# A change to a kernel

A Trainium2 kernel in raw Bass. Each change is traced through the code before it is run; then its result is given, and at the end why.

## The inputs

From the reference program:

~~~python
kernel_name = 'mk_adj_preln_d1_adj_256_2d266e'
_drawn_inputs = setup_inputs
def setup_inputs(seed: int = 0):
    np.random.seed(seed)
    _w = jnp.asarray
    def _rec_inputs():
        import jax
        import jax.numpy as jnp
        _gk = jax.random.key(seed)
        x = -0.0002928 + 1 * jax.random.normal(jax.random.fold_in(_gk, 1), (32, 512, 256), jnp.float32)
        _w = (1.0 + jnp.arange(512, dtype=jnp.float32)) ** -0.5
        _w = _w / _w.mean()
        _pij = jnp.clip(0.0078125 * _w[:, None] * _w[None, :], 0.0, 1.0)
        _a = jax.random.uniform(jax.random.fold_in(_gk, 2), (32, 512, 512)) < _pij
        adj = _a.astype(jnp.int32)
        return x, adj
    x, adj = _rec_inputs()
    def _L0_gnn_setup():
        import jax, jax.numpy as jnp
        import numpy as np
        OUT = 256
        NUM_LAYERS = 3
        def _gru_cell(inp, h, w_ih, w_hh, b_ih, b_hh):
            gi = inp @ w_ih.T + b_ih
            gh = h @ w_hh.T + b_hh
            i_r, i_z, i_n = jnp.split(gi, 3, axis=-1)
            h_r, h_z, h_n = jnp.split(gh, 3, axis=-1)
            r = jax.nn.sigmoid(i_r + h_r)
            z = jax.nn.sigmoid(i_z + h_z)
            n = jnp.tanh(i_n + r * h_n)
            return (1.0 - z) * n + z * h
        key = jax.random.key(seed)
        ks = jax.random.split(key, 8)
        B, N, D = (32, 512, 256)
        x = jax.random.normal(ks[0], (B, N, D), dtype=jnp.float32)
        adj = jax.random.randint(ks[1], (B, N, N), 0, 2, dtype=jnp.int32)
        s = 1.0 / np.sqrt(OUT)
        weight = jax.random.uniform(ks[2], (NUM_LAYERS, OUT, OUT), jnp.float32, -s, s)
        w_ih = jax.random.uniform(ks[3], (3 * OUT, OUT), jnp.float32, -s, s)
        w_hh = jax.random.uniform(ks[4], (3 * OUT, OUT), jnp.float32, -s, s)
        b_ih = jax.random.uniform(ks[5], (3 * OUT,), jnp.float32, -s, s)
        b_hh = jax.random.uniform(ks[6], (3 * OUT,), jnp.float32, -s, s)
        return {'x': x, 'adj': adj, 'weight': weight, 'w_ih': w_ih, 'w_hh': w_hh, 'b_ih': b_ih, 'b_hh': b_hh}
    _L0_gnn_all = _L0_gnn_setup()
    _L0_gnn_in = {k: v for k, v in _L0_gnn_all.items() if k in ('weight', 'w_ih', 'w_hh', 'b_ih', 'b_hh', )}
    del _L0_gnn_all
    return {
        "x": x,
        "adj": adj,
        "L0_gnn_weight": _L0_gnn_in["weight"],
        "L0_gnn_w_ih": _L0_gnn_in["w_ih"],
        "L0_gnn_w_hh": _L0_gnn_in["w_hh"],
        "L0_gnn_b_ih": _L0_gnn_in["b_ih"],
        "L0_gnn_b_hh": _L0_gnn_in["b_hh"],
    }
def setup_inputs(seed=0):
    import zlib
    import numpy as np
    out = dict(_drawn_inputs(seed))
    spreads = {}
    factors = {'L0_gnn_b_hh': 3.304}
    for name, (base, spread) in spreads.items():
        noise = np.random.default_rng([zlib.crc32(name.encode()), seed]).standard_normal(out[name].shape)
        drawn = base * np.exp(spread * noise) if base else spread * noise
        out[name] = jnp.asarray(drawn.astype(out[name].dtype))
    for name, factor in factors.items():
        out[name] = (out[name] * factor).astype(out[name].dtype)
    return out
~~~

## The kernel

This version passes the check below. Parts that the changes do not touch are left out, as marked.

~~~python
from contextlib import ExitStack
import concourse.bass as bass
from concourse import mybir
F32 = mybir.dt.float32
F16 = mybir.dt.float16
I32 = mybir.dt.int32
ALU = mybir.AluOpType
ACT = mybir.ActivationFunctionType
AX = mybir.AxisListType
P = 128
H_SCALE = 2.0 ** 3
AGG_SCALE = 2.0
W_SCALE = 2.0 ** 12
LN_EPS = 1e-5
WARM_UP = 40
POW2_BITS = 0x7F800000
def gnn_kernel(nc, x, adj, w_t, wih_t, whh_t, bih, bhh, out):
    B, N, D = x.shape
    LAYERS = w_t.shape[0]
    GATES = wih_t.shape[1]
    SC = N // P
    DC = D // P
    GC = GATES // P
    HN = N // 2
    FORMS = 4
    BLOCKS = 7
    G = 3
    PAIRS = B // 2
    ITEMS = 2 * LAYERS
    WCOLS = GATES // 2
    WPRODS = LAYERS * DC * 2
    PER_LAYER = DC * 2
    TURNS_PER_PAIR = 2 * LAYERS
    ctx = ExitStack()
    with ctx:
        def sb(name, shape, dt):
            return ctx.enter_context(nc.sbuf_tensor(name, shape, dt))
        def bank(name, shape, dt):
            return ctx.enter_context(nc.psum_tensor(name, shape, dt))
        def sem(name):
            return ctx.enter_context(nc.semaphore(name))
# ... lines 42 to 44 left out
        HALF = DC * HN
# ... lines 46 to 49 left out
        c22_sb = stage[:, spare + 2 * HALF:spare + 3 * HALF].rearrange("p (g t) -> p g t", g=DC)
# ... lines 51 to 53 left out
        wh_hi = sb("wh_hi", [P, BLOCKS, G, P], F16)
        wh_lo = sb("wh_lo", [P, BLOCKS, G, P], F16)
# ... lines 56 to 108 left out
        T1, T3, T2, T4 = range(FORMS)
# ... lines 110 to 114 left out
        a_ps = bank("a_ps", [P, DC, HN], F32)
        b_ps = bank("b_ps", [P, DC, HN], F32)
        p_ps = bank("p_ps", [P, DC, HN], F32)
        an_ps = bank("an_ps", [P, DC, HN], F32)
        bn_ps = bank("bn_ps", [P, DC, HN], F32)
        pn_ps = bank("pn_ps", [P, DC, HN], F32)
# ... lines 121 to 178 left out
        agg_lo_ready = sem("agg_lo_ready")
        ta_ready = [sem(f"ta_ready{k}") for k in range(FORMS)]
        ta_hi_ready = [sem(f"ta_hi_ready{k}") for k in range(FORMS)]
        ta_lo_ready = [sem(f"ta_lo_ready{k}") for k in range(FORMS)]
# ... lines 183 to 190 left out
        m1n_ready = sem("m1n_ready")
        m5_ready = sem("m5_ready")
        m5n_ready = sem("m5n_ready")
# ... lines 194 to 198 left out
        u2n_ready = sem("u2n_ready")
        u4_ready = sem("u4_ready")
        u4n_ready = sem("u4n_ready")
        u3_ready = sem("u3_ready")
        u3n_ready = sem("u3n_ready")
        c22_ready = sem("c22_ready")
        c22n_ready = sem("c22n_ready")
        rz11_ready = sem("rz11_ready")
        rz12_ready = sem("rz12_ready")
# ... lines 208 to 214 left out
        pre_ready = [[sem(f"pre_ready{j}{t}") for t in range(2)] for j in range(2)]
# ... lines 216 to 221 left out
        def graphs(p, m):
            return 2 * p + (m + 1)
        def loads(p):
            return 16 * p + 16
        def halves(p, q, j):
            return DC * ITEMS * p + (DC * q + j + 1)
        def items(p, q):
            return ITEMS * p + (q + 1)
        def cols(t):
            return slice(t * HN, (t + 1) * HN)
        def state(m, l, early):
            return hT[m] if l > 0 or early else h0T[m]
        def quarters(t):
            return t[:, :, :].rearrange("p c (k n) -> p (c k) n", n=HN)
        def raw(t, j, d):
            return t.rearrange("p c (g j i) -> p c g j i", g=G, i=P)[:, d, :, j, :]
        def raw_top(t, d):
            return t.rearrange("p c (g j i) -> p c g j i", g=G, i=P)[:, d, :, 0, :]
        def form_count(l, k):
            return k if l == 0 else FORMS + l
        def before(p, q):
            return (p, q - 1) if q > 0 else (p - 1, ITEMS - 1)
        def following(p, q):
            return (p, q + 1) if q < ITEMS - 1 else (p + 1, 0)
        def fin_turns(p):
            return 16 * 2 * (p + 1)
        def turns(p, l):
            return 16 * (TURNS_PER_PAIR * p + 2 * (l + 1))
        def product(n):
            l, c, g = n // PER_LAYER, n // 2 % DC, n % 2
            return l, c, slice(g * WCOLS, (g + 1) * WCOLS)
        def product_bank(n):
            return prod_ps[n % len(prod_ps)][:, 0:WCOLS]
        block = ctx.enter_context(nc.Block())
        @block.sync
        def _(sp):
            def graph(t, p, m):
                return t[bass.ds(2 * p + m, 1)].rearrange("b (c p) f -> (b p) c f", p=P)
            def load_adj(p, m):
                sp.dma_start(adj_in[m][:, :, :], graph(adj, p, m)).then_inc(adj_loaded[m], 16)
            def load_x(p, m):
                if p > 0:
                    sp.wait_ge(ln_centered, SC * graphs(p - 1, m))
                sp.dma_start(x_in[m][:, :, :], graph(x, p, m)).then_inc(x_loaded[m], 16)
            def store(p, m):
                sp.wait_ge(out_added, 2 * graphs(p, m))
                sp.dma_start(graph(out, p, m), x_out[m][:, :, :]).then_inc(stored[m], 16)
            def turn_h0(p, m, first=False):
                if not first:
                    sp.wait_ge(n12_ready, items(p - 1, ITEMS - 2 + m))
# ... lines 272 to 283 left out
            def turn_fin(p, m):
                for done, fin, tr in ((h_hi_ready, fin_hi[m], hT_hi[m][1]), (h_lo_ready, fin_lo[m], hT_lo[m][1])):
                    sp.wait_ge(done, items(p, ITEMS - 2 + m))
                    sp.dma_start_transpose(fin[:, :, :, :].rearrange("p d c i -> p (d c) i"),
                                           tr[:, :, :].rearrange("p d n -> p (d n)")).then_inc(fin_turned[m], 16)
            def load_xo(p, m, first):
                if not first:
                    sp.wait_ge(stored[m], loads(p - 1))
                sp.dma_start(x_out[m][:, :, :], graph(x, p, m)).then_inc(xo_loaded[m], 16)
            def pair(p, first=False, last=False):
                turn_h0(p, 1, first)
                if first:
# ... lines 296 to 343 left out
        def _(pool):
# ... lines 345 to 352 left out
            def rstd(p, m):
                pool.wait_ge(ln_eps_added, graphs(p, m))
                pool.tensor_tensor(ln_rstd[m][:, :], ln_ve[m][:, :], minus_half[:, :],
                                   ALU.pow).then_inc(ln_rstd_ready, 1)
            def sum_h0(p, m, first=False):
                if not first:
                    pool.wait_ge(h_new, items(p - 1, m))
                pool.wait_ge(turned[m], turns(p, 0))
                pool.tensor_tensor(state(m, 0, first)[:, :, :], hT_hi[m][0][:, :, :], hT_lo[m][0][:, :, :],
                                   ALU.add).then_inc(h0_summed, 1)
            def state_lo(p, q):
                l, m = q // 2, q % 2
                pool.wait_ge(h_hi_ready, items(p, q))
                pool.tensor_tensor(hT_lo[m][(l + 1) % 2][:, :, :], hT[m][:, :, :], hT_hi[m][(l + 1) % 2][:, :, :],
                                   ALU.subtract).then_inc(h_lo_ready, 1)
            def ta_low(p, q, k):
                pool.wait_ge(ta_hi_ready[k], items(p, q))
                pool.tensor_tensor(ta_lo[:, k, :], ta_sb[:, k, :], ta_hi[:, k, :],
                                   ALU.subtract).then_inc(ta_lo_ready[k], 1)
            def th13_low(p, q):
                pool.wait_ge(th13_hi_ready, items(p, q))
                pool.tensor_tensor(th_lo[:, 0:2, :], th_sb[:, 0:2, :], th_hi[:, 0:2, :],
                                   ALU.subtract).then_inc(th13_lo_ready, 1)
            def th24_low(p, q):
                pool.wait_ge(th24_hi_ready, items(p, q))
                pool.tensor_tensor(th_lo[:, 2:4, :], th_sb[:, 2:4, :], th_hi[:, 2:4, :],
                                   ALU.subtract).then_inc(th24_lo_ready, 1)
            def form_low(k):
                pool.wait_ge(form_hi_ready, k + 1)
                pool.tensor_tensor(wx_lo[:, 0, 3 + k, :, :], form_sb[:, k, :, :], wx_hi[:, 0, 3 + k, :, :],
                                   ALU.subtract).then_inc(form_lo_ready, 1)
            def formh_low(k):
                pool.wait_ge(formh_hi_ready, k + 1)
                pool.tensor_tensor(wh_lo[:, 3 + k, :, :], formh_sb[k], wh_hi[:, 3 + k, :, :],
                                   ALU.subtract).then_inc(formh_lo_ready, 1)
            def forms_low(l):
                pool.wait_ge(form_hi_ready, FORMS + l)
                pool.tensor_tensor(wx_lo[:, l, 3:3 + FORMS, :, :], form_sb[:, :, :, :], wx_hi[:, l, 3:3 + FORMS, :, :],
                                   ALU.subtract).then_inc(form_lo_ready, 1)
            def ln_lo(p, m):
                pool.wait_ge(ln_hi_ready, graphs(p, m))
                pool.tensor_tensor(nat_lo[m][:, :, :, :], ln_y[m][:, :, :, :], nat_hi[m][:, :, :, :],
                                   ALU.subtract).then_inc(ln_lo_ready, 1)
            def fin_sum(p, m):
                pool.wait_ge(fin_turned[m], fin_turns(p))
                pool.tensor_tensor(ln_y[m][:, :, :, :], fin_hi[m][:, :, :, :], fin_lo[m][:, :, :, :],
                                   ALU.add).then_inc(fin_summed, 1)
            def first_item():
                th24_low(0, 0)
                ta_low(0, 0, T1)
                ta_low(0, 0, T2)
                formh_low(2)
                form_low(2)
                ta_low(0, 0, T3)
                ln_lo(0, 1)
                formh_low(3)
# ... lines 409 to 412 left out
            def item(p, q, first, last):
                l, m = q // 2, q % 2
                th24_low(p, q)
                ta_low(p, q, T1)
                ta_low(p, q, T2)
                ta_low(p, q, T3)
                if q == 0:
                    sum_h0(p, 1)
                if q == ITEMS - 1 and not last:
                    sum_h0(p + 1, 0)
                state_lo(*before(p, q))
                ta_low(p, q, T4)
                if q < ITEMS - 1 or not last:
                    th13_low(*following(p, q))
                if q < 2 and not first:
                    fin_sum(p - 1, m)
                if l == LAYERS - 1 and not last:
                    ln_lo(p + 1, m)
                if q in (1 if first else 0, 3) and not last:
                    rstd(p + 1, q // 2)
                if first and q % 2 == 1 and l + 1 < LAYERS:
                    forms_low(l + 1)
                if q == ITEMS - 1 and last:
                    fin_sum(p, 0)
            def pair(p, first=False, last=False):
                for q in range(1 if first else 0, ITEMS):
                    item(p, q, first, last)
# ... lines 440 to 455 left out
        def _(act):
            def ln_center(p, m):
                act.wait_ge(ln_nb_ready, graphs(p, m))
                for c in range(SC):
                    act.activation(ln_y[m][:, :, c, :], x_in[m][:, c, :].rearrange("p (d i) -> p d i", i=P), ACT.Relu,
                                   bias=ln_nb[m][:, c:c + 1], scale=ln_rs[m][:, c:c + 1]).then_inc(ln_centered, 1)
            def ln_hi(p, m):
                act.wait_ge(ln_centered, SC * graphs(p, m))
                act.activation(nat_hi[m][:, :, :, :], ln_y[m][:, :, :, :], ACT.Copy).then_inc(ln_hi_ready, 1)
            def state_hi(p, q, first):
                l, m = q // 2, q % 2
                act.wait_ge(h_new, items(p, q))
                if l == 0 and not first:
                    act.wait_ge(fin_turned[m], fin_turns(p - 1))
                act.activation(hT_hi[m][(l + 1) % 2][:, :, :], hT[m][:, :, :], ACT.Copy).then_inc(h_hi_ready, 1)
            def ta_high(p, q, k):
                act.wait_ge(ta_ready[k], items(p, q))
                act.activation(ta_hi[:, k, :], ta_sb[:, k, :], ACT.Copy).then_inc(ta_hi_ready[k], 1)
            def th13_high(p, q):
                act.wait_ge(th13_ready, items(p, q))
                act.activation(th_hi[:, 0:2, :], th_sb[:, 0:2, :], ACT.Copy).then_inc(th13_hi_ready, 1)
            def th24_high(p, q):
                act.wait_ge(th4_ready, items(p, q))
                act.activation(th_hi[:, 2:4, :], th_sb[:, 2:4, :], ACT.Copy).then_inc(th24_hi_ready, 1)
            def r_gate(src, j, t):
                act.activation(r_sb[:, j, cols(t)], src[:, 0, :], ACT.Sigmoid, bias=bsum[:, j:j + 1],
                               scale=gate_unscale[:, 0:1]).then_inc(r_sig[j][t], 1)
            def z_gate(src, j, t):
                act.activation(z_sb[:, j, cols(t)], src[:, 1, :], ACT.Sigmoid, bias=bsum[:, DC + j:DC + j + 1],
                               scale=gate_unscale[:, 0:1]).then_inc(z_sig[j][t], 1)
            def tanh(j, part=slice(0, N)):
                act.activation(n_sb[:, j, part], pre_sb[:, j, part], ACT.Tanh,
                               bias=bih_sb[:, 2 * DC + j:2 * DC + j + 1],
                               scale=gate_unscale[:, 0:1]).then_inc(n_tanh, 1)
            def agg_high_first(p, q):
                act.wait_ge(agg_ready, halves(p, q, 0))
                act.activation(c12_sb[:, :], agg_ps[:, 0, HN:N], ACT.Copy,
                               scale=AGG_SCALE / H_SCALE).then_inc(c12_ready, 1)
                act.activation(agg_hi[:, 0, 0:HN], agg_ps[:, 0, 0:HN], ACT.Copy,
                               scale=AGG_SCALE / H_SCALE).then_inc(agg_hi_ready, 1)
            def agg_high_second(p, q):
                act.wait_ge(agg_ready, halves(p, q, 1))
                act.activation(agg_hi[:, 1, :], agg_ps[:, 1, :], ACT.Copy,
                               scale=AGG_SCALE / H_SCALE).then_inc(agg_hi_ready, 1)
            def copy_m1(p, q):
                act.wait_ge(m1_ready, items(p, q))
                act.activation(b_ps[:, :, :], a_ps[:, :, :], ACT.Copy).then_inc(m1_copied, 1)
            def copy_m1n(p, q):
                act.wait_ge(m1n_ready, items(p, q))
                act.activation(bn_ps[:, :, :], an_ps[:, :, :], ACT.Copy).then_inc(m1n_copied, 1)
            def copy_m5(p, q):
                act.wait_ge(m5_ready, items(p, q))
                act.activation(m5_sb, p_ps[:, :, :], ACT.Copy).then_inc(m5_copied, 1)
            def copy_m5n(p, q):
                act.wait_ge(m5n_ready, items(p, q))
                act.activation(m5n_sb, pn_ps[:, :, :], ACT.Copy).then_inc(m5n_copied, 1)
            def gates_second(p, q, last):
                act.wait_ge(c22_ready, items(p, q))
                r_gate(c22_sb, 1, 1)
                act.wait_ge(rz12_ready, items(p, q))
                z_gate(p_ps, 0, 1)
                r_gate(p_ps, 0, 1)
                if not last:
                    act.wait_ge(u3_ready, items(p, q))
                    act.wait_ge(u3n_ready, items(p, q))
                    th13_high(*following(p, q))
                z_gate(c22_sb, 1, 1)
                z_gate(a_ps, 0, 0)
                act.wait_ge(pre_ready[0][0], items(p, q))
                act.wait_ge(pre_ready[0][1], items(p, q))
                tanh(0)
            def first_item():
                agg_high_first(0, 0)
                th24_high(0, 0)
                ta_high(0, 0, T1)
                agg_high_second(0, 0)
                ta_high(0, 0, T2)
                act.wait_ge(b_covered, 2)
                copy_m1(0, 0)
                copy_m1n(0, 0)
                ln_center(0, 1)
                formh_high(2)
                form_high(2)
                copy_m5(0, 0)
                copy_m5n(0, 0)
                ta_high(0, 0, T3)
                ln_hi(0, 1)
                formh_high(3)
                form_high(3)
                ta_high(0, 0, T4)
                rawh_high_last()
                raw_high_last(0)
                act.wait_ge(rz11_ready, 1)
                r_gate(a_ps, 0, 0)
                gates_second(0, 0, False)
                act.activation(prod_sb[:, 1, :, :], prod_sb[:, 1, :, :], ACT.Copy,
                               scale=wx_scale[:, 0:1]).then_inc(wx_scaled, 1)
                act.wait_ge(wx_scaled, 2)
                raw_high_top(1)
                raw_high_last(1)
            def item(p, q, first, last):
                l, m = q // 2, q % 2
                ended = before(p, q)
                act.wait_ge(rz21_ready, items(*ended))
                r_gate(b_ps, 1, 0)
                agg_high_first(p, q)
                act.wait_ge(n21_ready, items(*ended))
                th24_high(p, q)
                ta_high(p, q, T1)
                agg_high_second(p, q)
                act.wait_ge(pre_ready[1][0], items(*ended))
                act.wait_ge(pre_ready[1][1], items(*ended))
                tanh(1)
                ta_high(p, q, T2)
                z_gate(b_ps, 1, 0)
                act.wait_ge(z_sig[1][0], items(*ended))
                copy_m1(p, q)
                copy_m1n(p, q)
                copy_m5(p, q)
                ta_high(p, q, T4)
                copy_m5n(p, q)
                ta_high(p, q, T3)
                if l == LAYERS - 1 and not last:
                    ln_hi(p + 1, m)
                state_hi(*ended, first)
                act.wait_ge(rz11_ready, items(p, q))
                r_gate(a_ps, 0, 0)
                if q in (3, 4) and not last:
                    ln_center(p + 1, q - 3)
                if first and q == 2:
                    raw_high_top(2)
                    raw_high_last(2)
                gates_second(p, q, last and q == ITEMS - 1)
                if first and q % 2 == 1 and l + 1 < LAYERS:
                    act.wait_ge(form_ready, FORMS * (l + 2))
                    act.activation(wx_hi[:, l + 1, 3:3 + FORMS, :, :], form_sb[:, :, :, :],
                                   ACT.Copy).then_inc(form_hi_ready, 1)
            def last_gates(p, q):
                act.wait_ge(pre_ready[1][1], items(p, q))
                tanh(1, cols(1))
                act.wait_ge(rz21_ready, items(p, q))
                r_gate(b_ps, 1, 0)
                z_gate(b_ps, 1, 0)
                act.wait_ge(pre_ready[1][0], items(p, q))
                tanh(1, cols(0))
            def pair(p, first=False, last=False):
                for q in range(1 if first else 0, ITEMS):
                    item(p, q, first, last)
            def raw_high_top(l):
                for d in range(DC):
                    act.activation(wx_hi[:, l, d, :, :], raw_top(prod_sb[:, l, :, :], d),
                                   ACT.Copy).then_inc(raw_hi_ready, 1)
            def raw_high_last(l):
                act.activation(wx_hi[:, l, 2, :, :], raw(prod_sb[:, l, :, :], 1, 1),
                               ACT.Copy).then_inc(raw_hi_ready, 1)
            def rawh_high_top():
                for d in range(DC):
                    act.activation(wh_hi[:, d, :, :], raw_top(whh_sb[:, :, :], d),
                                   ACT.Copy).then_inc(rawh_hi_ready, 1)
            def rawh_high_last():
                act.activation(wh_hi[:, 2, :, :], raw(whh_sb[:, :, :], 1, 1), ACT.Copy).then_inc(rawh_hi_ready, 1)
            def form_high(k):
                act.wait_ge(form_ready, k + 1)
                act.activation(wx_hi[:, 0, 3 + k, :, :], form_sb[:, k, :, :], ACT.Copy).then_inc(form_hi_ready, 1)
            def formh_high(k):
                act.wait_ge(formh_ready, k + 1)
                act.activation(wh_hi[:, 3 + k, :, :], formh_sb[k], ACT.Copy).then_inc(formh_hi_ready, 1)
            def copy_product(n):
                l, c, part = product(n)
# ... lines 625 to 632 left out
            ln_center(0, 0)
            ln_hi(0, 0)
            for n in range(5, 8):
                copy_product(n)
# ... lines 637 to 650 left out
            form_high(1)
            th13_high(0, 0)
            act.wait_ge(biases_ready, 2)
            first_item()
# ... lines 655 to 660 left out
        def _(dve):
            def ln_statistics(m):
                for c in range(SC):
                    dve.bn_stats(ln_st[m][:, c, :], x_in[m][:, c, :]).then_inc(ln_stats, 1)
            def ln_mean_var(m):
                for c in range(SC):
                    dve.bn_aggr(ln_mv[m][:, c, :], ln_st[m][:, c, :]).then_inc(ln_aggr, 1)
            def ln_eps(m):
                dve.tensor_scalar(ln_ve[m][:, :], ln_mv[m][:, :, 1], LN_EPS, None, ALU.add).then_inc(ln_eps_added, 1)
            def ln_scale(m):
                dve.tensor_scalar(ln_rs[m][:, :], ln_rstd[m][:, :], H_SCALE, None, ALU.mult).then_inc(ln_rs_ready, 1)
# ... lines 672 to 677 left out
            def make_mask(m):
                dve.tensor_scalar(mask[m][:, :, :], adj_in[m][:, :, :], 0.0, None,
                                  ALU.not_equal).then_inc(mask_ready, 1)
            def add_out(p, m):
                dve.wait_ge(xo_loaded[m], loads(p))
                dve.wait_ge(fin_summed, graphs(p, m))
                add_half(m, 0)
                add_half(m, 1)
            def add_half(m, d):
                part = x_out[m][:, :, d * P:(d + 1) * P]
                dve.scalar_tensor_tensor(out=part, in0=ln_y[m][:, d, :, :], scalar=1.0 / H_SCALE, in1=part,
                                         op0=ALU.mult, op1=ALU.add).then_inc(out_added, 1)
# ... lines 690 to 705 left out
            def th2_sum(p, q, early):
                dve.wait_ge(th13_ready, items(p, q))
                dve.tensor_tensor(th_sb[:, T2, :], quarters(state(q % 2, q // 2, early))[:, 3, :], th_sb[:, T1, :],
                                  ALU.subtract).then_inc(th2_ready, 1)
            def th4_sum(p, q, early):
                dve.wait_ge(th2_ready, items(p, q))
                dve.tensor_tensor(th_sb[:, T4, :], quarters(state(q % 2, q // 2, early))[:, 2, :], th_sb[:, T2, :],
                                  ALU.subtract).then_inc(th4_ready, 1)
            def ta_sum(p, q, k, src, scale, other, op):
                dve.scalar_tensor_tensor(out=ta_sb[:, k, :], in0=src, scalar=scale * AGG_SCALE / H_SCALE, in1=other,
                                         op0=ALU.mult, op1=op).then_inc(ta_ready[k], 1)
            def ta1_sum(p, q):
                dve.wait_ge(c12_ready, items(p, q))
                dve.wait_ge(agg_hi_ready, halves(p, q, 0))
                ta_sum(p, q, T1, agg_ps[:, 0, 0:HN], -1.0, c12_sb[:, :], ALU.add)
            def ta2_sum(p, q):
                dve.wait_ge(agg_hi_ready, halves(p, q, 1))
                dve.wait_ge(ta_ready[T1], items(p, q))
                ta_sum(p, q, T2, agg_ps[:, 1, HN:N], 1.0, ta_sb[:, T1, :], ALU.subtract)
            def ta3_sum(p, q):
                ta_sum(p, q, T3, agg_ps[:, 1, HN:N], 1.0, c12_sb[:, :], ALU.subtract)
            def ta4_sum(p, q):
                dve.wait_ge(ta_ready[T2], items(p, q))
                ta_sum(p, q, T4, agg_ps[:, 1, 0:HN], 1.0, ta_sb[:, T2, :], ALU.subtract)
            def low_agg(p, q, j):
                part = slice(0, HN) if j == 0 else slice(0, N)
                dve.scalar_tensor_tensor(out=agg_lo[:, j, part], in0=agg_ps[:, j, part], scalar=AGG_SCALE / H_SCALE,
                                         in1=agg_hi[:, j, part], op0=ALU.mult,
                                         op1=ALU.subtract).then_inc(agg_lo_ready, 1)
            def gate_n(p, q, j, t, src):
                dve.wait_ge(r_sig[j][t], items(p, q))
                dve.scalar_tensor_tensor(out=pre_sb[:, j, cols(t)], in0=src[:, 0, :], scalar=bhn[:, j:j + 1],
                                         in1=r_sb[:, j, cols(t)], op0=ALU.add, op1=ALU.mult).then_inc(gated[j][t], 1)
            def pre_n(p, q, j, t, src):
                dve.wait_ge(gated[j][t], items(p, q))
                dve.tensor_tensor(pre_sb[:, j, cols(t)], src[:, 1, :], pre_sb[:, j, cols(t)],
                                  ALU.add).then_inc(pre_ready[j][t], 1)
            def weigh(p, q, early):
                l, m = q // 2, q % 2
                dve.wait_ge(n_tanh, halves(p, q, DC - 1))
                dve.scalar_tensor_tensor(out=dif_sb[:, :, :], in0=n_sb[:, :, :], scalar=H_SCALE,
                                         in1=state(m, l, early)[:, :, :],
                                         op0=ALU.mult, op1=ALU.subtract).then_inc(dif_ready, 1)
                dve.wait_ge(z_sig[0][1], items(p, q))
                dve.wait_ge(z_sig[1][1], items(p, q))
                dve.wait_ge(z_sig[0][0], items(p, q))
                dve.wait_ge(z_sig[1][0], items(p, q))
                dve.wait_ge(dif_ready, items(p, q))
                dve.tensor_tensor(dif_sb[:, :, :], z_sb[:, :, :], dif_sb[:, :, :], ALU.mult).then_inc(zdif_ready, 1)
            def renew(p, q, early):
                l, m = q // 2, q % 2
                dve.wait_ge(zdif_ready, items(p, q))
                if l > 0:
                    dve.wait_ge(h_lo_ready, items(p, q - 2))
                elif not early:
                    dve.wait_ge(h_lo_ready, items(p - 1, ITEMS - 2 + m))
                dve.scalar_tensor_tensor(out=hT[m][:, :, :], in0=n_sb[:, :, :], scalar=H_SCALE, in1=dif_sb[:, :, :],
                                         op0=ALU.mult, op1=ALU.subtract).then_inc(h_new, 1)
            def last_update(n, t):
                p, q = PAIRS - 1, ITEMS - 1
                dve.wait_ge(n_tanh, halves(p, q, DC - 1) + n)
                dve.scalar_tensor_tensor(out=dif_sb[:, :, cols(t)], in0=n_sb[:, :, cols(t)], scalar=H_SCALE,
                                         in1=hT[1][:, :, cols(t)], op0=ALU.mult, op1=ALU.subtract).then_inc(dif_ready, 1)
# ... lines 769 to 776 left out
            def shared_sum(p, q):
                dve.wait_ge(u2_ready, items(p, q))
                dve.wait_ge(m5_copied, items(p, q))
                dve.tensor_tensor(p_ps[:, :, :], b_ps[:, :, :], m5_sb, ALU.add).then_inc(u4_ready, 1)
            def shared_sum_n(p, q):
                dve.wait_ge(u2n_ready, items(p, q))
                dve.wait_ge(m5n_copied, items(p, q))
                dve.tensor_tensor(pn_ps[:, :, :], bn_ps[:, :, :], m5n_sb, ALU.add).then_inc(u4n_ready, 1)
            def corner_sum(p, q):
                dve.wait_ge(u3_ready, items(p, q))
                dve.tensor_tensor(c22_sb, b_ps[:, :, :], m5_sb, ALU.add).then_inc(c22_ready, 1)
            def corner_sum_n(p, q):
                dve.wait_ge(u3n_ready, items(p, q))
                dve.tensor_tensor(c22n_sb[:, :, :], bn_ps[:, :, :], m5n_sb, ALU.add).then_inc(c22n_ready, 1)
            def first_item():
                raw_low_top(0)
# ... lines 793 to 795 left out
                low_agg(0, 0, 1)
                ta3_sum(0, 0)
                ta4_sum(0, 0)
                for k in (2, 3):
# ... lines 800 to 804 left out
                shared_sum_n(0, 0)
                dve.wait_ge(adj_loaded[1], 16)
                make_mask(1)
                rawh_low_last()
                raw_low_last(0)
                corner_sum(0, 0)
                corner_sum_n(0, 0)
                dve.wait_ge(formh_lo_ready, FORMS)
                dve.wait_ge(n11_ready, 1)
                gate_n(0, 0, 0, 0, an_ps)
                pre_n(0, 0, 0, 0, an_ps)
                dve.wait_ge(c22n_ready, 1)
                gate_n(0, 0, 1, 1, c22n_sb)
                pre_n(0, 0, 1, 1, c22n_sb)
                dve.wait_ge(n12_ready, 1)
                gate_n(0, 0, 0, 1, pn_ps)
                pre_n(0, 0, 0, 1, pn_ps)
                th13_sum(0, 1, True)
                dve.wait_ge(th24_lo_ready, 1)
                th2_sum(0, 1, True)
                th4_sum(0, 1, True)
            def item(p, q, first, last):
                l, m = q // 2, q % 2
                ended, coming = before(p, q), following(p, q)
                early = first and q < ITEMS - 1
                ahead = q in (1 if first else 0, 3) and not last
                offset = q in (2 if first else 1, 4) and not last
                g = q // 2
                dve.wait_ge(ta_lo_ready[T1], items(*ended))
                ta1_sum(p, q)
                dve.wait_ge(n21_ready, items(*ended))
                gate_n(*ended, 1, 0, bn_ps)
                pre_n(*ended, 1, 0, bn_ps)
                low_agg(p, q, 0)
                dve.wait_ge(ta_lo_ready[T2], items(*ended))
                ta2_sum(p, q)
                low_agg(p, q, 1)
                dve.wait_ge(ta_lo_ready[T4], items(*ended))
                ta4_sum(p, q)
                dve.wait_ge(ta_lo_ready[T3], items(*ended))
                ta3_sum(p, q)
                weigh(*ended, first)
                renew(*ended, first)
                shared_sum(p, q)
                if q < ITEMS - 1 or not last:
                    dve.wait_ge(th13_lo_ready, items(p, q))
                    th13_sum(*coming, early)
                shared_sum_n(p, q)
                dve.wait_ge(n11_ready, items(p, q))
                gate_n(p, q, 0, 0, an_ps)
                pre_n(p, q, 0, 0, an_ps)
                if offset:
                    ln_offset(p + 1, (q - 1) // 3 if not first else (q - 2) // 2)
                corner_sum(p, q)
                corner_sum_n(p, q)
                if q < ITEMS - 1 or not last:
                    dve.wait_ge(th24_lo_ready, items(p, q))
                    th2_sum(*coming, early)
                dve.wait_ge(c22n_ready, items(p, q))
                gate_n(p, q, 1, 1, c22n_sb)
                if q < ITEMS - 1 or not last:
                    th4_sum(*coming, early)
                if q in (1, 2) and not first:
                    dve.wait_ge(xo_loaded[q - 1], loads(p - 1))
                    dve.wait_ge(fin_summed, graphs(p - 1, q - 1))
                    add_half(q - 1, 0)
                pre_n(p, q, 1, 1, c22n_sb)
                if ahead:
                    dve.wait_ge(x_loaded[g], loads(p + 1))
                    ln_statistics(g)
                    dve.wait_ge(ln_stats, SC * graphs(p + 1, g))
                dve.wait_ge(n12_ready, items(p, q))
                gate_n(p, q, 0, 1, pn_ps)
                pre_n(p, q, 0, 1, pn_ps)
                if ahead:
                    ln_mean_var(g)
                    dve.wait_ge(ln_aggr, SC * graphs(p + 1, g))
                    ln_eps(g)
                if l == LAYERS - 1 and not last:
                    dve.wait_ge(adj_loaded[m], loads(p + 1))
                    make_mask(m)
                if q in (1, 2) and not first:
                    add_half(q - 1, 1)
                if first and q % 2 == 1 and l + 1 < LAYERS:
                    raw_low_top(l + 1)
                    raw_low_last(l + 1)
                    dve.wait_ge(form_lo_ready, form_count(l, FORMS))
                    for k in range(FORMS):
                        make_form(l + 1, k)
            def pair(p, first=False, last=False):
                for q in range(1 if first else 0, ITEMS):
                    item(p, q, first, last)
            def raw_low_top(l):
                for d in range(DC):
                    dve.wait_ge(raw_hi_ready, 3 * l + d + 1)
                    dve.tensor_tensor(wx_lo[:, l, d, :, :], raw_top(prod_sb[:, l, :, :], d), wx_hi[:, l, d, :, :],
                                      ALU.subtract).then_inc(raw_lo_ready, 1)
            def raw_low_last(l):
                dve.wait_ge(raw_hi_ready, 3 * l + 3)
                dve.tensor_tensor(wx_lo[:, l, 2, :, :], raw(prod_sb[:, l, :, :], 1, 1), wx_hi[:, l, 2, :, :],
                                  ALU.subtract).then_inc(raw_lo_ready, 1)
            def rawh_low_top():
                for d in range(DC):
                    dve.wait_ge(rawh_hi_ready, d + 1)
                    dve.tensor_tensor(wh_lo[:, d, :, :], raw_top(whh_sb[:, :, :], d), wh_hi[:, d, :, :],
                                      ALU.subtract).then_inc(rawh_lo_ready, 1)
            def rawh_low_last():
                dve.wait_ge(rawh_hi_ready, 3)
                dve.tensor_tensor(wh_lo[:, 2, :, :], raw(whh_sb[:, :, :], 1, 1), wh_hi[:, 2, :, :],
                                  ALU.subtract).then_inc(rawh_lo_ready, 1)
            def weight_sum(w, out, made, k):
                a, b, op = ((raw(w, 1, 0), raw(w, 1, 1), ALU.add), (out[0], raw(w, 0, 0), ALU.subtract),
                            (raw(w, 0, 0), raw(w, 1, 0), ALU.subtract), (raw(w, 0, 1), out[1], ALU.subtract))[k]
                return dve.tensor_tensor(out[k], a, b, op).then_inc(made, 1)
            def make_formh(k):
                if k in (1, 3):
                    dve.wait_ge(formh_ready, k)
                weight_sum(whh_sb[:, :, :], formh_sb, formh_ready, k)
            def make_form(l, k):
                if k in (1, 3):
                    dve.wait_ge(form_ready, FORMS * l + k)
                weight_sum(prod_sb[:, l, :, :], [form_sb[:, i, :, :] for i in range(FORMS)], form_ready, k)
            def first_mean(m):
                dve.wait_ge(ln_stats, SC * (m + 1))
                ln_mean_var(m)
                dve.wait_ge(ln_aggr, SC * (m + 1))
                ln_eps(m)
            def first_statistics(m):
                dve.wait_ge(x_loaded[m], 16)
                ln_statistics(m)
# ... lines 935 to 940 left out
            dve.wait_ge(w0_loaded, 16)
            dve.wait_ge(w_loaded, 16 * (LAYERS - 1))
            dve.tensor_reduce(wmax[:, 0:1], w_sb[:, :, :, :].rearrange("p a b c -> p (a b c)"), AX.X, ALU.max,
                              apply_absolute_value=True).then_inc(wmax_ready, 1)
# ... lines 945 to 1008 left out
            dve.wait_ge(n21_ready, items(PAIRS - 1, ITEMS - 1))
            gate_n(PAIRS - 1, ITEMS - 1, 1, 0, bn_ps)
            pre_n(PAIRS - 1, ITEMS - 1, 1, 0, bn_ps)
            last_update(1, 0)
            add_turned(PAIRS - 1, 1)
        @block.tensor
        def _(pe):
            def turn_out(m):
                for n, i in enumerate((1, 0)):
# ... lines 1018 to 1023 left out
                    last.then_inc(out_turned, 1)
            def weigh_block(dst, slots, gates, w_hi, w_lo, x_hi, x_lo, start=False):
                for s, g in zip(slots, gates):
                    pe.matmul(dst[:, s, :], w_hi[:, g, :], x_hi, start=start and s == slots[0], stop=False,
                              skip_group_check=True)
                    pe.matmul(dst[:, s, :], w_hi[:, g, :], x_lo, start=False, stop=False, skip_group_check=True)
                    last = pe.matmul(dst[:, s, :], w_lo[:, g, :], x_hi, start=False, stop=True, skip_group_check=True)
                return last
            def cover(dst):
                for c in range(SC):
                    at = dst[:, :, :].rearrange("p c t -> p (c t)")[:, c * P:(c + 1) * P]
                    mm = pe.matmul(at, ident_h[:, :], ident_h[:, :], start=c == 0, stop=True, skip_group_check=True)
                mm.then_inc(b_covered, 1)
            def item(p, q, first, last):
                l, m = q // 2, q % 2
                start = first and q == 0
                fresh = first and q % 2 == 0
                ended = before(p, q)
                t0, t1 = cols(0), cols(1)
                hh, hl = hT_hi[m][l % 2], hT_lo[m][l % 2]
                def rz(dst, w_hi, w_lo, k, x_hi, x_lo, begin=False):
                    return weigh_block(dst, (0, 1), (0, 1), w_hi[:, k, :, :], w_lo[:, k, :, :], x_hi, x_lo, begin)
                def cand_h(dst, k, x_hi, x_lo, begin=False):
                    return weigh_block(dst, (0,), (2,), wh_hi[:, k, :, :], wh_lo[:, k, :, :], x_hi, x_lo, begin)
                def cand_a(dst, k, x_hi, x_lo):
                    return weigh_block(dst, (1,), (2,), wxh[:, k, :, :], wxl[:, k, :, :], x_hi, x_lo)
                wxh, wxl = wx_hi[:, l, :, :, :], wx_lo[:, l, :, :, :]
                h11, h21, h22 = ((hh[:, d, t], hl[:, d, t]) for d, t in ((0, t0), (1, t0), (1, t1)))
                a11, a21, a22 = ((agg_hi[:, d, t], agg_lo[:, d, t]) for d, t in ((0, t0), (1, t0), (1, t1)))
                th = [(th_hi[:, k, :], th_lo[:, k, :]) for k in range(FORMS)]
                ta = [(ta_hi[:, k, :], ta_lo[:, k, :]) for k in range(FORMS)]
                A11, A12, A22, S1, S2, S3, S4 = range(BLOCKS)
                if l == 0:
                    pe.wait_ge(mask_ready, graphs(p, m))
# ... lines 1058 to 1061 left out
                for j in range(DC):
                    for c in range(SC):
                        pe.matmul(agg_ps[:, j, :], nat_hi[m][:, j, c, :], mask[m][:, c, :],
                                  start=c == 0, stop=False)
                        mm = pe.matmul(agg_ps[:, j, :], nat_lo[m][:, j, c, :], mask[m][:, c, :],
                                       start=False, stop=c == SC - 1)
                    mm.then_inc(agg_ready, 1)
                if l == 0:
                    pe.wait_ge(turned[m], turns(p, 0))
                if start:
                    pe.wait_ge(prod_copied, WPRODS)
                    cover(b_ps)
                    cover(bn_ps)
                    pe.wait_ge(rawh_lo_ready, 2)
                    rz(a_ps, wh_hi, wh_lo, A11, *h11, begin=True)
                    cand_h(an_ps, A11, *h11, begin=True)
                    pe.wait_ge(agg_lo_ready, 1)
                    pe.wait_ge(raw_lo_ready, 2)
                    rz(a_ps, wxh, wxl, A11, *a11).then_inc(m1_ready, 1)
                    cand_a(an_ps, A11, *a11).then_inc(m1n_ready, 1)
                    pe.wait_ge(th13_lo_ready, 1)
                    pe.wait_ge(formh_lo_ready, 1)
                    rz(p_ps, wh_hi, wh_lo, S1, *th[T1], begin=True)
                    cand_h(pn_ps, S1, *th[T1], begin=True)
                    pe.wait_ge(ta_lo_ready[T1], 1)
                    pe.wait_ge(form_lo_ready, 1)
                    rz(p_ps, wxh, wxl, S1, *ta[T1]).then_inc(m5_ready, 1)
                    cand_a(pn_ps, S1, *ta[T1]).then_inc(m5n_ready, 1)
                    pe.wait_ge(m1_copied, 1)
                    rz(a_ps, wh_hi, wh_lo, A12, *h21)
                    pe.wait_ge(th24_lo_ready, 1)
                    pe.wait_ge(formh_lo_ready, 2)
                else:
                    pe.wait_ge(r_sig[0][0], items(*ended))
                    pe.wait_ge(z_sig[0][0], items(*ended))
                    rz(a_ps, wh_hi, wh_lo, A11, *h11, begin=True)
                    pe.wait_ge(r_sig[0][1], items(*ended))
                    pe.wait_ge(z_sig[0][1], items(*ended))
                    pe.wait_ge(th13_lo_ready, items(p, q))
                    rz(p_ps, wh_hi, wh_lo, S1, *th[T1], begin=True)
                    pe.wait_ge(pre_ready[0][0], items(*ended))
                    cand_h(an_ps, A11, *h11, begin=True)
                    pe.wait_ge(agg_lo_ready, halves(p, q, 0))
                    if fresh:
                        pe.wait_ge(raw_lo_ready, 3 * l + 2)
                    rz(a_ps, wxh, wxl, A11, *a11).then_inc(m1_ready, 1)
                    pe.wait_ge(pre_ready[0][1], items(*ended))
                    cand_h(pn_ps, S1, *th[T1], begin=True)
                    pe.wait_ge(ta_lo_ready[T1], items(p, q))
                    if fresh:
                        pe.wait_ge(form_lo_ready, form_count(l, 1))
                    rz(p_ps, wxh, wxl, S1, *ta[T1]).then_inc(m5_ready, 1)
                    cand_a(an_ps, A11, *a11).then_inc(m1n_ready, 1)
                    pe.wait_ge(m1_copied, items(p, q))
                    rz(a_ps, wh_hi, wh_lo, A12, *h21)
                    cand_a(pn_ps, S1, *ta[T1]).then_inc(m5n_ready, 1)
                    pe.wait_ge(th24_lo_ready, items(p, q))
                rz(b_ps, wh_hi, wh_lo, S2, *th[T2])
                pe.wait_ge(m1n_copied, items(p, q))
                pe.wait_ge(ta_lo_ready[T2], items(p, q))
                if fresh:
                    pe.wait_ge(form_lo_ready, form_count(l, 2))
                cand_a(bn_ps, S2, *ta[T2])
                rz(b_ps, wxh, wxl, S2, *ta[T2]).then_inc(u2_ready, 1)
                cand_h(bn_ps, S2, *th[T2]).then_inc(u2n_ready, 1)
                cand_h(an_ps, A12, *h21)
                pe.wait_ge(agg_lo_ready, halves(p, q, 1))
                cand_a(an_ps, A12, *a21).then_inc(n11_ready, 1)
                rz(a_ps, wxh, wxl, A12, *a21).then_inc(rz11_ready, 1)
                pe.wait_ge(u4_ready, items(p, q))
                pe.wait_ge(ta_lo_ready[T3], items(p, q))
                if start:
                    pe.wait_ge(formh_lo_ready, 3)
                if fresh:
                    pe.wait_ge(form_lo_ready, form_count(l, 3))
                rz(b_ps, wh_hi, wh_lo, S3, *th[T3])
                rz(b_ps, wxh, wxl, S3, *ta[T3]).then_inc(u3_ready, 1)
                pe.wait_ge(u4n_ready, items(p, q))
                cand_h(bn_ps, S3, *th[T3])
                cand_a(bn_ps, S3, *ta[T3]).then_inc(u3n_ready, 1)
                if start:
                    pe.wait_ge(formh_lo_ready, 4)
                if fresh:
                    pe.wait_ge(form_lo_ready, form_count(l, 4))
                rz(p_ps, wh_hi, wh_lo, S4, *h22)
                rz(p_ps, wxh, wxl, S4, *a22).then_inc(rz12_ready, 1)
                cand_h(pn_ps, S4, *h22)
                cand_a(pn_ps, S4, *a22).then_inc(n12_ready, 1)
                pe.wait_ge(c22_ready, items(p, q))
                pe.wait_ge(ta_lo_ready[T4], items(p, q))
                if start:
                    pe.wait_ge(rawh_lo_ready, 3)
                if fresh:
                    pe.wait_ge(raw_lo_ready, 3 * l + 3)
                rz(b_ps, wh_hi, wh_lo, A22, *th[T4])
                rz(b_ps, wxh, wxl, A22, *ta[T4]).then_inc(rz21_ready, 1)
                pe.wait_ge(c22n_ready, items(p, q))
                cand_h(bn_ps, A22, *th[T4])
                cand_a(bn_ps, A22, *ta[T4]).then_inc(n21_ready, 1)
            def pair(p, first=False, last=False):
                for q in range(ITEMS):
                    item(p, q, first, last)
            pe.wait_ge(consts_ready, 2)
            for _ in range(WARM_UP):
                pe.matmul(an_ps[:, 0, 0:P], ident_h[:, :], ident_h[:, :], start=True, stop=True)
            pe.wait_ge(w0_loaded, 16)
            for n in range(WPRODS):
# ... lines 1169 to 1171 left out
                if n == PER_LAYER:
                    pe.wait_ge(w_loaded, 16 * (LAYERS - 1))
                if n >= len(prod_ps):
                    pe.wait_ge(prod_copied, n + 1 - len(prod_ps))
                for e in range(DC):
                    mm = pe.matmul(product_bank(n), w_sb[:, l, e, c * P:(c + 1) * P], wih_sb[:, e, part],
                                   start=e == 0, stop=e == DC - 1)
                mm.then_inc(prod_ready, 1)
                if n == 5:
                    pe.wait_ge(wmax_ready, 3)
# ... lines 1182 to 1190 left out
def kernel(x, adj, L0_gnn_weight, L0_gnn_w_ih, L0_gnn_w_hh, L0_gnn_b_ih, L0_gnn_b_hh):
# ... lines 1192 to 1202 left out
    }
    nc = bacc.Bacc("TRN2", target_bir_lowering=False, num_devices=1)
    args = [nc.dram_tensor(k, a.shape, mybir.dt.from_np(a.dtype), kind="ExternalInput").ap()
            for k, a in arrays.items()]
    args.append(nc.dram_tensor("out", x.shape, F32, kind="ExternalOutput").ap())
# ... lines 1208 to 1211 left out
~~~

## The check

Each version is built for the chip and then run in the instruction-level simulator with its race detector on. The run must end, and the outputs must be finite and agree with the reference within bounds. A version can fail by a data race, a semaphore race, a deadlock, NaN or inf, wrong values, a read of memory that it has not written, or a refusal by the build. The simulator fills memory that was never written with NaN and refuses most reads of bytes that still belong to an earlier tile.

## Change 1, to the kernel above

~~~diff
--- before.py
+++ after.py
@@ -512,15 +512,14 @@
             def gates_second(p, q, last):
                 act.wait_ge(c22_ready, items(p, q))
                 r_gate(c22_sb, 1, 1)
-                act.wait_ge(rz12_ready, items(p, q))
-                z_gate(p_ps, 0, 1)
-                r_gate(p_ps, 0, 1)
+                z_gate(c22_sb, 1, 1)
                 if not last:
                     act.wait_ge(u3_ready, items(p, q))
                     act.wait_ge(u3n_ready, items(p, q))
                     th13_high(*following(p, q))
-                z_gate(c22_sb, 1, 1)
-                z_gate(a_ps, 0, 0)
+                act.wait_ge(rz12_ready, items(p, q))
+                r_gate(p_ps, 0, 1)
+                z_gate(p_ps, 0, 1)
                 act.wait_ge(pre_ready[0][0], items(p, q))
                 act.wait_ge(pre_ready[0][1], items(p, q))
                 tanh(0)
@@ -547,6 +546,7 @@
                 raw_high_last(0)
                 act.wait_ge(rz11_ready, 1)
                 r_gate(a_ps, 0, 0)
+                z_gate(a_ps, 0, 0)
                 gates_second(0, 0, False)
                 act.activation(prod_sb[:, 1, :, :], prod_sb[:, 1, :, :], ACT.Copy,
                                scale=wx_scale[:, 0:1]).then_inc(wx_scaled, 1)
@@ -566,20 +566,21 @@
                 act.wait_ge(pre_ready[1][0], items(*ended))
                 act.wait_ge(pre_ready[1][1], items(*ended))
                 tanh(1)
-                ta_high(p, q, T2)
                 z_gate(b_ps, 1, 0)
                 act.wait_ge(z_sig[1][0], items(*ended))
                 copy_m1(p, q)
+                ta_high(p, q, T2)
+                copy_m5(p, q)
                 copy_m1n(p, q)
-                copy_m5(p, q)
+                copy_m5n(p, q)
                 ta_high(p, q, T4)
-                copy_m5n(p, q)
                 ta_high(p, q, T3)
-                if l == LAYERS - 1 and not last:
-                    ln_hi(p + 1, m)
                 state_hi(*ended, first)
                 act.wait_ge(rz11_ready, items(p, q))
                 r_gate(a_ps, 0, 0)
+                z_gate(a_ps, 0, 0)
+                if l == LAYERS - 1 and not last:
+                    ln_hi(p + 1, m)
                 if q in (3, 4) and not last:
                     ln_center(p + 1, q - 3)
                 if first and q == 2:
@@ -838,11 +839,11 @@
                 low_agg(p, q, 0)
                 dve.wait_ge(ta_lo_ready[T2], items(*ended))
                 ta2_sum(p, q)
+                dve.wait_ge(ta_lo_ready[T3], items(*ended))
+                ta3_sum(p, q)
                 low_agg(p, q, 1)
                 dve.wait_ge(ta_lo_ready[T4], items(*ended))
                 ta4_sum(p, q)
-                dve.wait_ge(ta_lo_ready[T3], items(*ended))
-                ta3_sum(p, q)
                 weigh(*ended, first)
                 renew(*ended, first)
                 shared_sum(p, q)
@@ -1099,35 +1100,38 @@
                     pe.wait_ge(z_sig[0][1], items(*ended))
                     pe.wait_ge(th13_lo_ready, items(p, q))
                     rz(p_ps, wh_hi, wh_lo, S1, *th[T1], begin=True)
-                    pe.wait_ge(pre_ready[0][0], items(*ended))
-                    cand_h(an_ps, A11, *h11, begin=True)
                     pe.wait_ge(agg_lo_ready, halves(p, q, 0))
                     if fresh:
                         pe.wait_ge(raw_lo_ready, 3 * l + 2)
                     rz(a_ps, wxh, wxl, A11, *a11).then_inc(m1_ready, 1)
+                    pe.wait_ge(pre_ready[0][0], items(*ended))
+                    cand_h(an_ps, A11, *h11, begin=True)
                     pe.wait_ge(pre_ready[0][1], items(*ended))
                     cand_h(pn_ps, S1, *th[T1], begin=True)
+                    cand_a(an_ps, A11, *a11).then_inc(m1n_ready, 1)
                     pe.wait_ge(ta_lo_ready[T1], items(p, q))
                     if fresh:
                         pe.wait_ge(form_lo_ready, form_count(l, 1))
                     rz(p_ps, wxh, wxl, S1, *ta[T1]).then_inc(m5_ready, 1)
-                    cand_a(an_ps, A11, *a11).then_inc(m1n_ready, 1)
+                    cand_a(pn_ps, S1, *ta[T1]).then_inc(m5n_ready, 1)
                     pe.wait_ge(m1_copied, items(p, q))
-                    rz(a_ps, wh_hi, wh_lo, A12, *h21)
-                    cand_a(pn_ps, S1, *ta[T1]).then_inc(m5n_ready, 1)
                     pe.wait_ge(th24_lo_ready, items(p, q))
                 rz(b_ps, wh_hi, wh_lo, S2, *th[T2])
+                pe.wait_ge(agg_lo_ready, halves(p, q, 1))
+                mm = rz(a_ps, wxh, wxl, A12, *a21)
+                if start:
+                    mm.then_inc(rz11_ready, 1)
                 pe.wait_ge(m1n_copied, items(p, q))
+                cand_h(bn_ps, S2, *th[T2])
                 pe.wait_ge(ta_lo_ready[T2], items(p, q))
                 if fresh:
                     pe.wait_ge(form_lo_ready, form_count(l, 2))
-                cand_a(bn_ps, S2, *ta[T2])
                 rz(b_ps, wxh, wxl, S2, *ta[T2]).then_inc(u2_ready, 1)
-                cand_h(bn_ps, S2, *th[T2]).then_inc(u2n_ready, 1)
+                if not start:
+                    rz(a_ps, wh_hi, wh_lo, A12, *h21).then_inc(rz11_ready, 1)
+                cand_a(bn_ps, S2, *ta[T2]).then_inc(u2n_ready, 1)
                 cand_h(an_ps, A12, *h21)
-                pe.wait_ge(agg_lo_ready, halves(p, q, 1))
                 cand_a(an_ps, A12, *a21).then_inc(n11_ready, 1)
-                rz(a_ps, wxh, wxl, A12, *a21).then_inc(rz11_ready, 1)
                 pe.wait_ge(u4_ready, items(p, q))
                 pe.wait_ge(ta_lo_ready[T3], items(p, q))
                 if start:
~~~

### Trace

1. The hunks, in order.
 - `gates_second`: `z_gate(c22_sb, 1, 1)` moves up, the `rz12_ready` gates move below `th13_high`, and `z_gate(a_ps, 0, 0)` leaves.
 - ACT `first_item`: `z_gate(a_ps, 0, 0)` is added after `r_gate(a_ps, 0, 0)`.
 - ACT `item`: `ta_high` T2, `copy_m5`, `copy_m1n`, `copy_m5n` and `ln_hi` are reordered; `z_gate(a_ps)` joins.
 - DVE `item`: `ta3_sum` moves before `low_agg(p, q, 1)`.
 - PE `item`: the a_ps/an_ps/pn_ps/bn_ps groups are reordered, the `agg_lo_ready` half-1 wait moves up, and `rz11_ready` moves to another matmul.

2. Does a moved z gate overwrite `z_sb` too early? `z_gate(a_ps)` in item q follows `state_hi(*ended)`, which waits `h_new` for items(ended). `renew` waits `zdif_ready`, so the earlier `weigh` has read `z_sb`. `weigh` still waits all four `z_sig` counters, so the new gate order does not reach it. In the last item `last_update` is partly left out; its printed line waits `n_tanh`.

3. Are the gate inputs complete? a_ps: both gates follow `rz11_ready`, and PE reopens the bank only after `r_sig[0][0]` and `z_sig[0][0]`. p_ps: both gates follow `rz12_ready`, and PE waits `r_sig[0][1]` and `z_sig[0][1]`. c22: both follow `c22_ready`; the next `corner_sum` follows `weigh`, which waits `z_sig[1][1]`, and `gate_n` waits `r_sig[1][1]`.

4. PE `rz11_ready`. At start (p=0, q=0), the h21 product stays in the start branch, then a21 runs with the increment: value 1. At q=1, a21 carries none and h21 increments: value 2. The last item (p=15, q=5) brings 96 = items(15, 5). One increment per item, on the final a_ps matmul; the Trainium skill states that MATMULs complete in program order.

5. Could a21 be added before M1 is copied out of a_ps? `m1_copied` is waited in both branches ahead of it. Its operands: `agg_lo_ready` halves(p, q, 1) covers `agg_lo`, and DVE reached that `low_agg` after `agg_hi_ready` of half 1. The A12 weights are slot d=1, covered by `raw_lo_ready` 3*l+2 (2 at start).

6. bn_ps: `cand_h` now opens the addition and `cand_a` carries `u2n_ready`. Both follow `m1n_copied`; `cand_a` follows `ta_lo_ready[T2]`, `cand_h` follows `th24_lo_ready`. No `start` is used, so accumulation onto the copied data relies on bits already set by `cover`, unchanged. an_ps A12 still follows `m1n_copied`; an_ps and pn_ps openings keep `pre_ready[0][0]` and `pre_ready[0][1]`.

7. DVE order. `ta3_sum` reads agg_ps half 1 and c12; the `agg_hi_ready` wait in `ta2_sum` precedes it. Overwriting ta_sb T3 follows `ta_lo_ready[T3]` of ended. `ta4_sum` is now the last agg_ps reader; does PE overwrite agg_ps while it reads? PE waits `ta_lo_ready[T4]` and `ta_lo_ready[T3]` of item q before leaving it, so the next aggregation is ordered even without lines 1058 to 1061.

8. Cycle between ACT and PE? ACT, middle item: `copy_m1` needs m1, which needs `low_agg` half 0 only. `ta_high` T2 needs `ta2_sum`, which needs `agg_high_second`, already issued. `copy_m5` needs ta_lo T1, whose `ta_high` came earlier. `copy_m1n` and `copy_m5n` need earlier DVE `pre_ready`. PE then waits `m1_copied`, th24 low, and half-1 `agg_lo`; DVE supplies the last after ta2 and ta3, needing no new PE result. `renew` precedes `shared_sum`, so `state_hi` is released before rz11 is needed. Everything advances.

9. Pool: T3 then `state_lo` then T4; ACT issues T4, T3, `state_hi`, so each is fed. Does the later `ln_hi` stall Pool? `ln_lo` sits after `th13_low(following)`, which needs `th13_high` in `gates_second`, already later than `ln_hi`. At q=4, `ln_hi(p+1, 0)` still precedes `ln_center(p+1, 1)`; `ln_center(p+1, 0)` ran at q=3. nat_hi[m] was consumed once `agg_high_second` passed. The sync turns are partly left out.

10. First trip: the half-1 `agg_lo` wait needs value 2. `low_agg(0, 0, 1)` stands before `shared_sum_n(0, 0)`; lines 793 to 795 are left out, and no printed line makes it depend on u2. ACT issues `agg_high_second(0, 0)` before `copy_m1`, so its side is free.

11. Copies: `copy_m1` follows the `z_sig[1][0]` wait, and r's read of b_ps is finished through `pre_ready[1][0]`. m5 and m5n slots: their readers `corner_sum` and `corner_sum_n` preceded `c22_ready` and `c22n_ready`, hence n21, which ACT waited. `th13_high` still follows `u3_ready` and `u3n_ready`, after T1 and T3 are consumed.

12. Weighing: no fault was found. The riskiest new access is the a21 product into a_ps ahead of h21; `pe.wait_ge(agg_lo_ready, halves(p, q, 1))` together with the `m1_copied` wait closes it. The left-out lines hold the remaining risk. The forecast is a pass.

Verdict before the run: it passes the check (chance of passing: 90 in 100).

### Result

The version deadlocked.

~~~text
DeadlockException: Deadlock detected!
simulate(): machine quiescent with 23 timeline(s) still parked — deadlock:
  core 0 I-1337: parked on SemWait { wait: SyncWait { sync_type: semaphore, id: 174, ant_name: Some("th13_ready"), wait_mode: sem_ge_imm, wait_value: Some(2), wait_reg: None }, receive_overhead_ns: 8 }
  core 0 I-2437: parked on SemWait { wait: SyncWait { sync_type: semaphore, id: 204, ant_name: Some("r_sig01"), wait_mode: sem_ge_imm, wait_value: Some(1), wait_reg: None }, receive_overhead_ns: 7 }
  core 0 I-4058: parked on SemWait { wait: SyncWait { sync_type: semaphore, id: 204, ant_name: Some("r_sig01"), wait_mode: sem_ge_imm, wait_value: Some(1), wait_reg: None }, receive_overhead_ns: 12 }
  core 0 I-81: parked on SemWait { wait: SyncWait { sync_type: semaphore, id: 223, ant_name: Some("h_hi_ready"), wait_mode: sem_ge_imm, wait_value: Some(1), wait_reg: None }, receive_overhead_ns: 0 }
  core 0 I-907: parked on SemWait { wait: SyncWait { sync_type: semaphore, id: 175, ant_name: Some("th13_hi_ready"), wait_mode: sem_ge_imm, wait_value: Some(2), wait_reg: None }, receive_overhead_ns: 35 }
[cut]
~~~

## Trying a fix

The message, cut after five of 23 waits, shows ACT's `th13_high(0, 1)` waiting for `th13_ready` 2. The two `r_sig01` waits for 1 fit DVE's `gate_n(0, 0, 0, 1, pn_ps)` and PE's item 1; their order is not given. Pool's `th13_low(0, 1)` waits for `th13_hi_ready` 2. `h_hi_ready` 1 needs `state_hi(0, 0)`, later on ACT. Change 1 put `r_gate(p_ps, 0, 1)` behind `th13_high`, but DVE `first_item` issues `th13_sum(0, 1, True)` only after the `gate_n` that needs that gate. That is a cycle. A repair can supply item 1's sum before that `gate_n`. Moving the sum keeps the new ACT order. DVE `item` already places `th13_sum(*coming, early)` ahead of its gates, so no other printed place has the slip.

~~~diff
--- before.py
+++ after.py
@@ -818,8 +818,8 @@
                 gate_n(0, 0, 1, 1, c22n_sb)
                 pre_n(0, 0, 1, 1, c22n_sb)
+                th13_sum(0, 1, True)
                 dve.wait_ge(n12_ready, 1)
                 gate_n(0, 0, 0, 1, pn_ps)
                 pre_n(0, 0, 0, 1, pn_ps)
-                th13_sum(0, 1, True)
                 dve.wait_ge(th24_lo_ready, 1)
                 th2_sum(0, 1, True)
~~~

The sum now needs nothing from `r_gate(p_ps, 0, 1)`, so `th13_high` can finish and release the gate. Its overwrite of `th_sb` is still ordered: DVE waited `n11_ready`, which PE raises after `th13_lo_ready` 1. Pool's state sum likely precedes its parked `th13_low`. No count changes. The remaining risk is a second fault in later items, above all around left-out waits in the aggregation, the sync turns and the final update. Chance of passing: 86 in 100.

The patched version passed the check.

The run confirms that issuing `th13_sum(0, 1, True)` before the `r_sig[0][1]` wait cures the fault; the patched version was not run on a chip. Change 1 stays whole. In the first item `gate_n(0, 0, 0, 1, pn_ps)` now queues behind the sum. Putting `r_gate(p_ps, 0, 1)` back ahead of `th13_high` in ScalarE's `gates_second(0, 0, False)` would also break this cycle. "Ahead of its gates" holds for item (p, q) alone: `gate_n(*ended, 1, 0, bn_ps)` comes earlier. The place of Pool's state sum was a guess at left-out lines.

## Why change 1 failed

An engine's queue is in order, so a wait must not stand ahead of an increment that the awaited producer itself needs. Before change 1, `r_gate(p_ps, 0, 1)` stood before `th13_high` and protected the first item. The rule comes from the code's in-order queues; the Trainium skill's page on debugging hangs lists unsatisfiable semaphore waits as a cause, so a chip would hang too (not run).

The trace in hindsight. Step 8 went wrong by scope: it traced "ACT, middle item" and concluded "Everything advances". Step 10, the first trip, looked only at `agg_lo` and the first copies. Step 11 met the moved line, "`th13_high` still follows `u3_ready` and `u3n_ready`", but tested only whether T1 and T3 had been consumed. It never asked who supplies the second `th13_ready`, or what that supplier waits for.

Step 1 had already listed the `rz12_ready` gates as moving below `th13_high`. `first_item` on VectorE is a separate body, and its tail is printed. Reading that tail against the new ScalarE order would have shown the fault. Of the lines that decide, only the body of `th13_sum` is left out, and its name and the wait in `th2_sum` point to `th13_ready`.

Step 12's "no fault was found" was wrong, and so was placing the remaining risk in the left-out lines, since the calls that deadlock are printed. Its named risk, the a21 product, is not where the run stopped, and the patched version passes with that product's new order intact. The recounted values of steps 4 and 5 hold.

To carry over. When a change moves a wait ahead of an increment on one in-order engine, check in every body that calls it, the peeled first item included, whether the awaited producer is queued, directly or through other engines, behind a wait for that increment.
